# A change to a kernel

A Trainium2 kernel in raw Bass. Each change is traced through the code before it is run; then its result is given, and at the end why.

## The inputs

From the reference program:

~~~python
kernel_name = 'mk_prb_d1_jaxref_r8_287ab4'
~~~

The reference program's inputs, by name, type and shape:

~~~text
L0_attn_x: float32 [1, 2048, 128]
L0_attn_Wqkv: float32 [384, 128]
L0_attn_Wout: float32 [128, 128]
L0_attn_bout: float32 [128]
L0_ffn_wqkv: float32 [2, 128, 1536]
L0_ffn_q_scale: float32 [2, 64]
L0_ffn_k_scale: float32 [2, 64]
L0_ffn_wo: float32 [2, 512, 128]
L0_ffn_ln_g: float32 [2, 128]
L0_ffn_ln_b: float32 [2, 128]
L0_ffn_w1: float32 [2, 128, 682]
L0_ffn_b1: float32 [2, 682]
L0_ffn_w2: float32 [2, 341, 128]
L0_ffn_b2: float32 [2, 128]
~~~

## The kernel

This version passes the check below. Parts that the changes do not touch are left out, as marked.

~~~python
from contextlib import ExitStack
import numpy as np
import concourse.bass as bass
import concourse.mybir as mybir
from concourse.alu_op_type import AluOpType as ALU
F32 = mybir.dt.float32
F32R = mybir.dt.float32r
BF16 = mybir.dt.bfloat16
ACT = mybir.ActivationFunctionType
AX = mybir.AxisListType
P = 128
N = 2048
DIM = 128
TILES = N // P
LAYERS = 2
HEADS, DH = 8, 64
HALF = DH // 2
INNER = HEADS * DH
WINDOW = 64
CHUNKS = INNER // P
# ... lines 21 to 25 left out
SPANS = N // WIDE
MASKED = -1e30
PATCH, SHIFT = 20, 2
# ... lines 29 to 33 left out
A_STEP = 2 * BLOCK
# ... lines 35 to 37 left out
W_PART = 3 * INNER // W_PARTS
# ... lines 39 to 42 left out
def constants():
    half_idx = np.arange(0, DH, 2, dtype=np.float32)
    inv_freq = (1.0 / 10000.0 ** (half_idx / DH)).astype(np.float32)
    t = np.arange(N, dtype=np.float32)
    freqs = (t[:, None] * inv_freq[None, :]).astype(np.float32).astype(np.float64)
    base = (half_idx.astype(np.float64) + 0.4 * DH) / (1.4 * DH)
    scale = base[None, :] ** ((t.astype(np.float64)[:, None] - N // 2) / (WINDOW // 2))
    cos, sin = np.cos(freqs), np.sin(freqs)
    def table(parts):
        full = np.stack([np.concatenate(x, 1) for x in parts], 1).astype(np.float32)
        return np.ascontiguousarray(full.reshape(TILES, P, 2, DH).transpose(1, 0, 2, 3))
    qs, ks = scale * QK_SCALE, 1.0 / scale
    cos_t = table([(cos * qs, cos * qs), (cos * ks, cos * ks)])
    sin_t = table([(sin * qs, -sin * qs), (sin * ks, -sin * ks)])
    ident = np.eye(P, dtype=np.float32)
    i = np.arange(P)[:, None] % WINDOW
    j = np.arange(2 * WINDOW)[None, :]
    usual = np.where((j >= i) & (j <= i + WINDOW), 0.0, MASKED)
    first = np.where((j >= WINDOW) & (j <= i + WINDOW), 0.0, MASKED)
    own = np.where(np.arange(P)[:, None] < WINDOW, first, usual)
    mask = np.stack([np.tile(usual, (1, 4)), np.tile(own, (1, 4))], 1)
    center = ident - 1.0 / P
# ... lines 65 to 70 left out
    small = np.concatenate([ident, center, mean, value_mask, head_of], 1).astype(np.float32)
    masks = np.concatenate([ident, mask.reshape(P, -1)], 1).astype(np.float32)
# ... lines 73 to 78 left out
def after(eng, sem, count):
    if not isinstance(count, int) or count > 0:
        eng.wait_ge(sem, count)
def over_tiles(eng, step):
    for t in range(-1, TILES + 2):
        step(t, t % 2)
H_PARTS = [(slice(0, 64), 0), (slice(64, P), 1)]
def is_at(t, value):
    return isinstance(t, int) and t == value
def norm_span(t):
    first = TILES - 2
    return t - first if isinstance(t, int) and first <= t < first + SPANS - 1 else None
def there(t, count=TILES):
    return not isinstance(t, int) or 0 <= t < count
# ... lines 93 to 105 left out
def build(nc, x, a_wqkv_t, a_wout_t, wqkv, q_scale, k_scale, wo, w1, w2, vectors_d,
          cos_d, sin_d, small_d, masks_d, out):
    ctx = ExitStack()
    with ctx:
        def sb(name, shape, dt=F32):
            return ctx.enter_context(nc.sbuf_tensor(name, shape, dt))
        def sem(name):
            return ctx.enter_context(nc.semaphore(name))
        small = sb("small", [P, 4 * P + 4])
        ident, center_w, mean_w = small[:, 0:P], small[:, P:2 * P], small[:, 2 * P:3 * P]
# ... lines 116 to 118 left out
        cos_w = sb("cos_w", [P, TILES, 2, DH])
        sin_w = sb("sin_w", [P, TILES, 2, DH])
        qk_scale = sb("qk_scale", [P, LAYERS, 2, DH])
        a_wqkv_s = sb("a_wqkv_s", [P, 3 * DIM])
        a_wout_s = sb("a_wout_s", [P, DIM])
        wqkv_hi = sb("wqkv_hi", [P, LAYERS, 3 * INNER], F32R)
        wqkv_lo = sb("wqkv_lo", [P, LAYERS, 3 * INNER], F32R)
        wo_s = sb("wo_s", [P, LAYERS, CHUNKS, DIM])
        w1_hi = sb("w1_hi", [P, LAYERS, 2 * HID], F32R)
        w1_lo = sb("w1_lo", [P, LAYERS, 2 * HID], F32R)
        w_raw = sb("w_raw", [P, 3 * INNER])
# ... lines 130 to 135 left out
        x_raw = sb("x_raw", [P, TILES, DIM])
        xn_tok = sb("xn_tok", [P, TILES, DIM])
        stats = sb("stats", [P, TILES, 6])
        mv = sb("mv", [P, TILES, 2])
        ln0 = sb("ln0", [P, TILES])
        rstd0 = sb("rstd0", [P, TILES])
# ... lines 142 to 149 left out
        wqkv_raw = [x1_shift[:, 1:1 + 3 * INNER], w_raw[:]]
# ... lines 151 to 153 left out
        sq = sb("sq", [P, 2 * INNER])
        ss = sb("ss", [P, 2 * HEADS])
        ssc = sb("ssc", [P, 2 * HEADS])
        lnss = sb("lnss", [P, 2 * HEADS])
        rnorm = sb("rnorm", [P, 2 * HEADS])
        qkn = sb("qkn", [P, 2 * INNER])
        rot1 = sb("rot1", [P, 2 * INNER])
        rot2 = sb("rot2", [P, 2 * INNER])
        q_t = sb("q_t", [P, CHUNKS, P])
        k_t = [sb(f"k_t{i}", [P, CHUNKS, WINDOW + P]) for i in range(2)]
        v_tok = [sb(f"v_tok{i}", [P, INNER]) for i in range(2)]
        v_off = [sb(f"v_off{i}", [P, INNER]) for i in range(2)]
        neg_max = sb("neg_max", [P, 8])
        row_sum = sb("row_sum", [P, 8])
        row_inv = sb("row_inv", [P, 8])
# ... lines 169 to 178 stand in the diff
        sum_t = probs_n[:, 4:8, :].rearrange("p a k -> p (a k)")
        out_s = o_t
        flat = {name: b[:].rearrange("p a k -> p (a k)")
                for name, b in (("probs", probs), ("probs_n", probs_n), ("probs_t", probs_t[0]))}
        a_v = [b[0:4 * PATCH, 0:4 * DIM].rearrange("p (j d) -> p j d", j=4) for b in (flat["probs"], o_t)]
        a_pt = flat["probs"][0:4 * PATCH, WIDE:2 * WIDE]
        a_k = flat["probs_n"][:, 0:4 * A_WIN].rearrange("p (h c) -> p h c", h=4)
        a_x = flat["probs_n"][:, WIDE:WIDE + A_WIN]
        a_q = flat["probs_n"][:, WIDE + P:WIDE + P + A_WIN]
        a_rep = flat["probs_t"][:, 0:16 * PATCH].rearrange("p (j r i) -> p j r i", j=4, r=4)
        a_p = flat["probs_t"][:, 16 * PATCH:32 * PATCH].rearrange("p (h k) -> p h k", k=PATCH)
        a_pn = flat["probs_t"][:, 32 * PATCH:48 * PATCH].rearrange("p (h k) -> p h k", k=PATCH)
# ... lines 191 to 195 left out
        ps = ctx.enter_context(nc.psum_tensor("ps", [P, 8 * WIDE], F32))
        def bank(b, n=1):
            return ps[:, b * WIDE:(b + n) * WIDE]
        qk_ps = bank(0, 2)
        v_ps = bank(2)
        s_ps = [bank(3), bank(4)]
        ot_ps = bank(5)
        y_ps = ot_ps
        turn_ps = bank(6, 2)
# ... lines 205 to 229 left out
        h_split = sem("h_split")
# ... lines 231 to 259 left out
        patch_rest_done = sem("patch_rest_done")
        tables_done = sem("tables_done")
        b2_done = sem("b2_done")
        masks_done = sem("masks_done")
        qk_ready = sem("qk_ready")
        v_ready = sem("v_ready")
        sq_done = sem("sq_done")
# ... lines 267 to 275 stand in the diff
        v_off_in = sem("v_off_in")
        s_ready = sem("s_ready")
# ... lines 278 to 287 stand in the diff
        x1_shifted = sem("x1_shifted")
        cen_ready = sem("cen_ready")
        ln_sq_done = sem("ln_sq_done")
        var_ready = sem("var_ready")
        ln_log_done = sem("ln_log_done")
        ln_rstd_done = sem("ln_rstd_done")
        hn_scaled = sem("hn_scaled")
# ... lines 295 to 306 left out
        def _(sp):
# ... lines 308 to 313 left out
            sp.dma_start(cos_w[:], cos_d).then_inc(tab_in, 16)
            sp.dma_start(sin_w[:], sin_d).then_inc(tab_in, 16)
            for part, scale in enumerate((q_scale, k_scale)):
                sp.dma_start(qk_scale[:, :, part, :], scale.partition_broadcast(P)).then_inc(tab_in, 16)
# ... lines 318 to 325 left out
            def shift_values(n, parity):
                after(sp, v_evac, n + 1)
                sp.dma_start(v_off[parity][0:WINDOW, :], v_tok[1 - parity][WINDOW:P, :]).then_inc(v_off_in, 16)
                sp.dma_start(v_off[parity][WINDOW:P, :], v_tok[parity][0:WINDOW, :]).then_inc(v_off_in, 16)
            sp.wait_ge(zeroed, 8)
            for layer in range(LAYERS):
                def step(t, parity):
                    if there(t):
                        shift_values(t + layer * TILES, parity)
                over_tiles(sp, step)
                if layer < LAYERS - 1:
                    sp.wait_ge(rot_done, 2 * TILES * (layer + 1))
                    sp.dma_start(cos_w[:], cos_d).then_inc(tab_in, 16)
                    sp.dma_start(sin_w[:], sin_d).then_inc(tab_in, 16)
# ... lines 340 to 345 left out
        def _(pool):
# ... lines 347 to 350 left out
            pool.memset(v_tok[1][:], 0.0).then_inc(zeroed, 1)
# ... lines 352 to 357 left out
            for table in (cos_w, sin_w):
                for part in range(2):
                    pool.tensor_tensor(table[:, :, part, :], table[:, :, part, :],
                                       qk_scale[:, 0, part, :].unsqueeze(1).broadcast_to([P, TILES, DH]),
                                       ALU.mult).then_inc(tables_done, 1)
# ... lines 363 to 368 left out
            pool.wait_ge(tables_done, 4)
            pool.wait_ge(masks_done, 1)
            pool.wait_ge(xin0_done, SPANS)
            def split_input(layer, g):
                jj = SPANS * layer + g
                pool.wait_ge(h_rounded, 2 * jj + 2)
                for rows, at in H_PARTS:
                    span = slice(at + g * WIDE, at + (g + 1) * WIDE)
                    pool.tensor_tensor(h_lo[rows, span], xin[rows, 1 + g * WIDE:1 + (g + 1) * WIDE], h_hi[rows, span],
                                       ALU.subtract).then_inc(h_split, 1)
            def sum_rotated(n):
                after(pool, x1_shifted, 2 * n - 6)
                after(pool, rot_done, 2 * n + 2)
                for part in range(2):
                    after(pool, qkt_ready, 2 * n + (part - 1))
                    span = slice(part * INNER, (part + 1) * INNER)
# ... lines 385 to 399 stand in the diff
            for layer in range(LAYERS):
# ... lines 401 to 423 stand in the diff
                    pool.wait_ge(h_split, 2 * SPANS)
                    pool.wait_ge(w1_in, 16)
                    for other in range(LAYERS):
                        pool.tensor_copy(w1_hi[:, other, :], w1_raw[:, other, :]).then_inc(w1_split, 1)
                        pool.wait_ge(w1_split, 2 * other + 1)
                        pool.tensor_tensor(w1_lo[:, other, :], w1_raw[:, other, :], w1_hi[:, other, :],
                                           ALU.subtract).then_inc(w1_split, 1)
                    split_wqkv(1)
                    pool.tensor_copy(x_patch[:, PATCHED:N], xin[:, 1 + PATCHED:1 + N]).then_inc(patch_rest_done, 1)
# ... lines 433 to 439 stand in the diff
        @block.tensor
        def _(pe):
            def turn_input(g):
                pe.wait_ge(xn_done, 4 * g + 4)
                if g != 2:
                    after(pe, xin0_done, min(g, 2))
                for q in range(4):
                    mm = pe.transpose(t0_ps[g][:, q * P:(q + 1) * P], xn_tok[:, 4 * g + q, :], ident)
                mm.then_inc(xn_tr, 1)
            def input_tile(n):
                at = n % TILES * P
                return h_hi[:, at:at + P], h_lo[:, at:at + P]
# ... lines 452 to 457 stand in the diff
                                 (wqkv_hi[:, layer, span], wqkv_lo[:, layer, span]))
                mm.then_inc(qk_ready, 1)
            def turn_patch_probs(t):
                after(pe, a_pn_done, t + 1)
                for g in range(QUADS):
                    mm = pe.transpose(a_tp[0:4 * PATCH, g * P:(g + 1) * P],
                                      a_pn[:, 4 * g:4 * g + 4, :].rearrange("p h k -> p (h k)"), ident)
                mm.then_inc(a_tp_done, 1)
            def patch_scores(t):
                for j in range(4):
                    at = BLOCK * (j // 2) + j % 2
                    for g in range(QUADS):
                        mm = pe.matmul(a_s[32 * j:32 * j + 32, g, :],
# ... lines 471 to 473 left out
                mm.then_inc(a_s_done, 1)
            def weigh_patch_values(t, parity):
# ... lines 476 to 478 left out
                if is_at(t, 0):
                    pe.wait_ge(xin0_done, SPANS)
                for j in range(4):
                    for g in range(QUADS):
                        mm = pe.matmul(a_op[32 * j:32 * j + 32, 32 * g:32 * g + 32],
                                       a_pt[:, g * P + 32 * j:g * P + 32 * j + 32],
                                       a_v[parity][:, j, 32 * g:32 * g + 32], start=True, stop=True)
                mm.then_inc(a_op_done, 1)
# ... lines 487 to 492 left out
            def project_patch_values(t):
                after(pe, a_v_done, t)
                for j in range(4):
                    mm = pe.matmul(a_vr[0:4 * PATCH, j * DIM:(j + 1) * DIM],
                                   a_rep[:, j, :, :].rearrange("p r i -> p (r i)"),
                                   a_wqkv_s[:, 2 * DIM:3 * DIM], start=True, stop=True)
                mm.then_inc(a_vr_done, 1)
            def turn_patch_out(t):
                after(pe, a_o_done, t + 1)
                pe.transpose(a_op[:, P:2 * P], a_o[:], ident).then_inc(a_ot_done, 1)
            def patch_step(t, parity):
# ... lines 504 to 507 left out
                if is_at(t, 1):
# ... lines 509 to 537 left out
            project_qk(0, 1)
            pe.wait_ge(a_out_done, A_STEPS)
            pe.wait_ge(masks_done, 1)
            pe.wait_ge(w_in, 16)
            for layer in range(LAYERS):
                def project_v(n):
                    after(pe, v_evac, n)
# ... lines 545 to 553 stand in the diff
                    mm.then_inc(qkt_ready, 1)
# ... lines 555 to 561 stand in the diff
                            for g in range(2):
                                rows = slice(64 * g, 64 * g + 64)
                                mm = pe.matmul(s_ps[g][w * WINDOW:(w + 1) * WINDOW, c * P:(c + 1) * P],
                                               q_t[rows, c, w * WINDOW:(w + 1) * WINDOW],
                                               k_t[parity][rows, c, w * WINDOW:w * WINDOW + P],
# ... lines 567 to 592 stand in the diff
                        mm = pe.matmul(y_ps[:, 0:P], wo_s[:, layer, c, :], o_t[:, c * P:(c + 1) * P],
                                       start=(c == 0), stop=(c == CHUNKS - 1))
                    mm.then_inc(y_ready, 1)
                def centered(j):
                    jj = SPANS * layer + j
# ... lines 598 to 603 stand in the diff
                    pe.matmul(cen_ps[j % 2], center_w, x1_shift[:, j * WIDE:(j + 1) * WIDE],
                              start=True, stop=True).then_inc(cen_ready, 1)
                def variance(j):
                    jj = SPANS * layer + j
                    after(pe, ln_sq_done, jj + 1)
                    after(pe, ln_log_done, jj)
                    pe.matmul(var_ps, mean_w, ln_sq, start=True, stop=True).then_inc(var_ready, 1)
                def step(t, parity):
                    n = t + layer * TILES
# ... lines 613 to 615 left out
                        scores(n, parity, mask)
                    if there(t - 2):
                        project_out(n - 2)
                    if j is not None:
                        centered(j)
                    if there(t + 2) and not is_at(t, -1):
                        project_qk(layer, n + 2)
# ... lines 623 to 639 stand in the diff
                if layer == LAYERS - 1:
                    pe.wait_ge(patch_rest_done, 1)
                def turn_out(j):
                    after(pe, x2_done, SPANS * layer + j + 1)
                    after(pe, out_done, j)
                    for q in range(4):
                        mm = pe.transpose(tr_ps[:, q * P:(q + 1) * P], sum_t[:, q * P:(q + 1) * P], ident)
                    mm.then_inc(tr_ready, 1)
                def span(j):
                    jj = j + SPANS * layer
                    early = early_tile(layer, j)
                    after(pe, hn_split, 2 * jj + 2)
                    for c, (at, size) in enumerate(HID_PARTS):
# ... lines 653 to 657 left out
                        if is_at(j, 1) and c == 1:
# ... lines 659 to 661 left out
                        if is_at(j, 1) and c == 0:
                            centered(SPANS - 1)
                        if early is not None and c == 1:
# ... lines 665 to 667 left out
                            project_qk(layer + 1, TILES * (layer + 1) + early)
# ... lines 669 to 673 left out
                    for c, (at, size) in enumerate(HID_PARTS):
                        after(pe, hh_done, 3 * jj + (c + 1))
                        mm = pe.matmul(ffn_ps, w2_s[0:size, layer, c, :], hh[c][0:size, :],
                                       start=(c == 0 and layer < LAYERS - 1), stop=(c == 2))
                    mm.then_inc(ffn_ready, 1)
# ... lines 679 to 683 left out
        def _(act):
# ... lines 685 to 710 left out
            def patch_step(t, parity):
# ... lines 712 to 725 left out
                if t in (0, 1):
                    if t == 0:
                        act.wait_ge(wqkv_in[0], 16)
                    round_part(0, t * W_PART)
                if 2 <= t < 2 + SPANS:
                    round_input(0, t - 2)
                if t in (4, 5):
# ... lines 733 to 743 stand in the diff
                    act.wait_ge(const_in, 16)
                    input_rstd(0)
                    take_input(0)
                    input_rstd(1)
                if t == 0:
                    input_rstd(2)
                    input_rstd(3)
# ... lines 751 to 755 left out
                if t == A_STEPS:
                    norms(0)
            over_patches(act, patch_step, in_front)
            inverse_norms(0)
            norms(1)
            for layer in range(LAYERS):
                def take_v(n, parity):
                    after(act, v_ready, n + 1)
                    after(act, v_off_in, 32 * n)
                    act.copy(v_tok[parity][:], v_ps).then_inc(v_evac, 1)
                def take_q(n):
                    after(act, qkt_ready, 2 * n + 1)
                    act.copy(q_t[:], turn_ps[:, 0:INNER].rearrange("p (c q) -> p c q", c=CHUNKS)).then_inc(qkt_evac, 1)
                k_new = turn_ps[:, INNER:].rearrange("p (c k) -> p c k", c=CHUNKS)
                def take_k(n, parity):
                    after(act, qkt_ready, 2 * n + 2)
                    act.copy(k_t[parity][:, :, WINDOW:], k_new).then_inc(qkt_evac, 1)
                def pass_k_on(parity, layers_last):
                    if layers_last:
                        act.memzero(k_t[1 - parity][:, :, 0:WINDOW]).then_inc(qkt_evac, 1)
                    else:
# ... lines 777 to 783 stand in the diff
                                           bias=neg_max[:, k:k + 1], accum_out=row_sum[:, k:k + 1])
                    e.then_inc(probs_done, 1)
                def take_probs(n, parity):
# ... lines 787 to 795 stand in the diff
                    jj = SPANS * layer + j
                    after(act, cen_ready, jj + 1)
                    after(act, ss_done, 2 * TILES * (layer + 1))
                    after(act, var_ready, jj)
                    act.activation(ln_sq, cen_ps[j % 2], ACT.Square).then_inc(ln_sq_done, 1)
                def norm_rstd(j):
                    jj = SPANS * layer + j
                    after(act, var_ready, jj + 1)
                    act.activation(ln_log, var_ps, ACT.Ln, bias=eps_s[:, 0:1]).then_inc(ln_log_done, 1)
                    after(act, ln_log_done, jj + 1)
                    after(act, rot_summed, 2 * TILES * (layer + 1))
                    after(act, hn_scaled, jj - 1)
                    act.activation(ln_rstd[j % 2], ln_log, ACT.Exp, scale=-0.5).then_inc(ln_rstd_done, 1)
                def step(t, parity):
                    n = t + layer * TILES
                    j = norm_span(t)
                    if there(t):
                        exps(n, 0)
# ... lines 814 to 836 stand in the diff
                act.preload_act_table_set("gelu_and_others")
                if layer == 0:
                    act.wait_ge(fw_in, 16 * 5)
                def span(j):
                    jj = j + SPANS * layer
                    early = early_tile(layer, j)
                    for c, (at, size) in enumerate(HID_PARTS):
# ... lines 844 to 849 left out
                        if is_at(j, 1) and c == 0:
                            square(SPANS - 1)
                    if early is not None:
                        norms(TILES * (layer + 1) + early)
                    if early is not None or is_at(j, 1):
                        act.preload_act_table_set("natural_log_exp_and_others")
                        if is_at(j, 1):
                            norm_rstd(SPANS - 1)
                        elif early == 0:
                            inverse_norms(TILES * (layer + 1) + early)
# ... lines 860 to 864 left out
        def _(dve):
# ... lines 866 to 872 left out
            def stage_patches(t):
# ... lines 874 to 876 left out
                for s in range(SHIFT):
                    of = a_x[:, 0:A_STEP].rearrange("p (b i s) -> p b i s", b=2, s=SHIFT)[:, :, :, s]
                    dve.tensor_copy(a_rep.rearrange("p (b s) r i -> p b s r i", s=SHIFT)[:, :, s],
                                    of.unsqueeze(2).broadcast_to([P, 2, 4, PATCH])).then_inc(a_staged, 1)
            def patch_values(t, parity):
                after(dve, a_vr_done, t + 1)
                after(dve, a_op_done, t - 1)
                dve.tensor_tensor(a_v[parity], a_vr[0:4 * PATCH, :].rearrange("p (j d) -> p j d", j=4),
                                  value_mask[0:4 * PATCH, :].unsqueeze(1).broadcast_to([4 * PATCH, 4, DIM]),
                                  ALU.mult).then_inc(a_v_done, 1)
            def patch_differences(t):
# ... lines 888 to 892 left out
                dve.tensor_tensor(a_dif[:].rearrange("p (g h) k -> p g h k", g=4), s4,
                                  a_max[:].rearrange("p (g h) -> p g h", g=4).unsqueeze(3)
                                  .broadcast_to([P, 4, 4, PATCH]), ALU.subtract).then_inc(a_dif_done, 1)
            def put_patches(t):
                after(dve, a_ot_done, t + 1)
                blocks = PATCH_BLOCKS - 2 * (A_STEPS - 1) if is_at(t, A_STEPS - 1) else 2
                for s in range(SHIFT):
                    to = x_patch[:, cols(t * A_STEP, A_STEP)].rearrange("p (b i s) -> p b i s", b=2, s=SHIFT)
                    of = a_op[:, P:2 * P].rearrange("p (b s i) -> p b s i", b=2, s=SHIFT)
                    o = dve.tensor_copy(to[:, 0:blocks, :, s], of[:, 0:blocks, s, 0:PATCH])
                o.then_inc(a_out_done, 1)
            def patch_step(t, parity):
# ... lines 905 to 908 left out
                if there(t, A_STEPS):
# ... lines 910 to 914 left out
                    dve.reciprocal(a_inv[:], a_sum[:]).then_inc(a_inv_done, 1)
                if there(t - 1, A_STEPS):
                    after(dve, a_op_done, t)
                    dve.tensor_copy(a_o[:], a_op[:, 0:DIM]).then_inc(a_o_done, 1)
                if there(t, A_STEPS):
                    after(dve, a_inv_done, t + 1)
                    after(dve, a_tp_done, t)
                    dve.tensor_tensor(a_pn, a_p, a_inv[:].unsqueeze(2).broadcast_to([P, A_HEADS, PATCH]),
                                      ALU.mult).then_inc(a_pn_done, 1)
            def sum_squares(n):
# ... lines 925 to 944 stand in the diff
                                  qk_scale[:, layer, part, :].unsqueeze(1).broadcast_to([P, TILES, DH]),
                                  ALU.mult).then_inc(tables_done, 1)
            def normalize_input(g):
                dve.wait_ge(rstd0_done, g + 1)
                for t in range(4 * g, 4 * g + 4):
                    dve.tensor_scalar(xn_tok[:, t, :], x_raw[:, t, :], mv[:, t, 0:1], rstd0[:, t:t + 1],
                                      ALU.subtract, ALU.mult).then_inc(xn_done, 1)
            def in_front(t):
# ... lines 953 to 957 left out
                    dve.wait_ge(xin0_done, 1)
                if t == 0:
                    normalize_input(1)
                    input_stats(2)
                    input_stats(3)
                    normalize_input(2)
                    normalize_input(3)
# ... lines 965 to 990 stand in the diff
                                      ALU.add).then_inc(x1_done, 1)
                def normalize(j):
                    jj = SPANS * layer + j
                    span = slice(j * WIDE, (j + 1) * WIDE)
                    after(dve, ln_rstd_done, jj + 1)
                    dve.tensor_tensor(hn[:, span], cen_ps[j % 2], ln_rstd[j % 2], ALU.mult).then_inc(hn_scaled, 1)
                    after(dve, hn_scaled, jj + 1)
                    dve.tensor_scalar(hn[:, span], hn[:, span], vec_s[:, layer:layer + 1],
                                      vec_s[:, 2 + layer:3 + layer], ALU.mult, ALU.add).then_inc(hn_done, 1)
                def split_normalized(j):
                    jj = SPANS * layer + j
                    span = slice(j * WIDE, (j + 1) * WIDE)
                    after(dve, hn_done, jj + 1)
                    dve.tensor_copy(hn_hi[:, span], hn[:, span]).then_inc(hn_split, 1)
                    after(dve, hn_split, 2 * jj + 1)
                    dve.tensor_tensor(hn_lo[:, span], hn[:, span], hn_hi[:, span], ALU.subtract).then_inc(hn_split, 1)
                def step(t, parity):
# ... lines 1008 to 1028 stand in the diff
                if layer == 0:
                    dve.wait_ge(fw_in, 16 * 5)
                over_tiles(dve, step)
                if layer == LAYERS - 1:
                    dve.tensor_tensor(b2_out[:], vec_s[:, 5:6], vec_s[:, 6:7], ALU.add).then_inc(b2_done, 1)
                    dve.wait_ge(b2_done, 1)
                def put_out(j):
# ... lines 1036 to 1040 left out
                def span(j):
                    jj = j + SPANS * layer
                    early = early_tile(layer, j)
                    for c, (at, size) in enumerate(HID_PARTS):
                        after(dve, gelu_done, 3 * jj + (c + 1))
                        after(dve, lin_ready, 3 * jj + (c + 1))
                        after(dve, ffn_ready, jj)
                        dve.scalar_tensor_tensor(hh[c][0:size, :], lin_ps[c % 2][0:size, :],
                                                 b1_s[0:size, layer, 0, c:c + 1], gelu_s[c % 2][0:size, :],
                                                 ALU.add, ALU.mult).then_inc(hh_done, 1)
                        if layer < LAYERS - 1 and j == 0 and c > 0:
                            scale_table(layer + 1, cos_w, c - 1)
                        if layer < LAYERS - 1 and j == 1 and c < 2:
# ... lines 1054 to 1062 stand in the diff
                        put_out(j - 1)
                    after(dve, ffn_ready, jj + 1)
                    if layer < LAYERS - 1:
                        dve.scalar_tensor_tensor(xin[:, cols(j * WIDE + 1, WIDE)], ffn_ps,
# ... lines 1067 to 1073 stand in the diff
                    if is_at(j, 1):
                        normalize(SPANS - 1)
                for j in range(SPANS):
                    span(j)
                if layer == LAYERS - 1:
                    put_out(SPANS - 1)
def kernel(**inputs):
# ... lines 1081 to 1106 left out
~~~

## The check

Each version is built for the chip and then run in the instruction-level simulator with its race detector on. The run must end, and the outputs must be finite and agree with the reference within bounds. A version can fail by a data race, a semaphore race, a deadlock, NaN or inf, wrong values, a read of memory that it has not written, or a refusal by the build. The simulator fills memory that was never written with NaN and refuses most reads of bytes that still belong to an earlier tile.

## Change 1, to the kernel above

~~~diff
--- before.py
+++ after.py
@@ -169,10 +169,11 @@
         probs = sb("probs", [P, 8, P])
         probs_n = sb("probs_n", [P, 8, P])
         probs_t = [sb("probs_t", [P, 8, P]), w_raw[:, 0:8 * P].rearrange("p (a k) -> p a k", a=8)]
+        o_tok = sb("o_tok", [P, INNER])
         o_t = sb("o_t", [P, INNER])
         def halves(tensor):
             return [tensor[:, 0:WIDE], tensor[:, WIDE:2 * WIDE]]
-        (ln_sq, ln_log), ln_rstd = halves(sq), halves(rot2)
+        (ln_sq, ln_log), ln_rstd = halves(sq), halves(rot1)
         gelu_s = v_off
         hh = probs[:].rearrange("p a k -> p (a k)").rearrange("p (a k) -> p a k", k=WIDE)
         hh = [hh[:, 0, :], hh[:, 1, :], probs_n[:, 0:4, :].rearrange("p a k -> p (a k)")]
@@ -267,9 +268,9 @@
         ss_done = sem("ss_done")
         lnss_done = sem("lnss_done")
         rnorm_done = sem("rnorm_done")
-        qkn_done = sem("qkn_done")
         rot_done = sem("rot_done")
         rot_summed = sem("rot_summed")
+        rot_scaled = sem("rot_scaled")
         qkt_ready = sem("qkt_ready")
         qkt_evac = sem("qkt_evac")
         v_evac = sem("v_evac")
@@ -278,10 +279,11 @@
         max_done = sem("max_done")
         probs_done = sem("probs_done")
         inv_done = sem("inv_done")
-        probs_n_done = sem("probs_n_done")
         pt_ready = sem("pt_ready")
         pt_evac = [sem(f"pt_evac{g}") for g in range(2)]
         ot_ready = sem("ot_ready")
+        o_scaled = sem("o_scaled")
+        o_turned = sem("o_turned")
         ot_evac = sem("ot_evac")
         y_ready = sem("y_ready")
         x1_done = sem("x1_done")
@@ -385,15 +387,15 @@
                     to, first, second = (b[:, span].rearrange("p (h s d) -> p h s d", h=HEADS, s=2)
                                          for b in (qkn, rot1, rot2))
                     pool.tensor_tensor(to, first, second[:, :, ::-1, :], ALU.add).then_inc(rot_summed, 1)
-            def normalize(n, g):
-                after(pool, x1_shifted, 2 * n - 4)
-                after(pool, inv_done, 2 * n + (g + 1))
-                after(pool, pt_ready, 2 * n + (g - 1))
-                pool.tensor_tensor(probs_n[:, 4 * g:4 * g + 4, :], probs[:, 4 * g:4 * g + 4, :],
-                                   row_inv[:, 4 * g:4 * g + 4].unsqueeze(2).broadcast_to([P, 4, P]),
-                                   ALU.mult).then_inc(probs_n_done, 1)
+            def scale_rotated(n):
+                after(pool, rnorm_done, n + 1)
+                for part in range(2):
+                    after(pool, rot_summed, 2 * n + (part + 1))
+                    of = qkn[:, part * INNER:(part + 1) * INNER].rearrange("p (h d) -> p h d", d=DH)
+                    pool.tensor_tensor(of, of, rnorm[:, part * HEADS:(part + 1) * HEADS].unsqueeze(2)
+                                       .broadcast_to([P, HEADS, DH]), ALU.mult).then_inc(rot_scaled, 1)
             def shift_x1(n, t, ended):
-                after(pool, probs_n_done, ended)
+                after(pool, rot_scaled, ended)
                 after(pool, x1_done, n + 1)
                 pool.tensor_copy(x1_shift[0:64, cols(t * P, P)], x1[0:64, cols(t * P, P)]).then_inc(x1_shifted, 1)
                 pool.tensor_copy(x1_shift[64:P, cols(t * P + 1, P)], x1[64:P, cols(t * P, P)]).then_inc(x1_shifted, 1)
@@ -401,23 +403,25 @@
                 n0 = layer * TILES
                 def step(t, parity):
                     n = t + n0
-                    if there(t + 1) and not is_at(t, -1):
+                    if there(t + 1) and (layer == 0 or t >= 0):
                         sum_rotated(n + 1)
-                    if there(t):
-                        for g in range(2):
-                            normalize(n, g)
+                        scale_rotated(n + 1)
                     if layer > 0 and t == 0:
-                        pool.wait_ge(probs_n_done, 2 * n + 2)
+                        pool.wait_ge(rot_scaled, 2 * n + 4)
                         split_input(layer, SPANS - 1)
                         pool.wait_ge(h_split, 2 * SPANS * (layer + 1))
                     if there(t - 2):
-                        shift_x1(n - 2, t - 2, 2 * n + 2 if there(t) else 2 * (n0 + TILES))
+                        shift_x1(n - 2, t - 2, 2 * n + 4 if there(t + 1) else 2 * (n0 + TILES))
                 if layer > 0:
                     pool.wait_ge(tables_done, 4 * (layer + 1))
-                    for g in range(SPANS - 1):
+                    for g in range(SPANS - 2):
                         split_input(layer, g)
+                    pool.wait_ge(h_split, 2 * SPANS * (layer + 1) - 4)
+                    sum_rotated(n0)
+                    scale_rotated(n0)
+                    pool.wait_ge(rot_scaled, 2 * n0 + 2)
+                    split_input(layer, SPANS - 2)
                     pool.wait_ge(h_split, 2 * SPANS * (layer + 1) - 2)
-                    sum_rotated(n0)
                 if layer == 0:
                     for g in range(SPANS):
                         split_input(layer, g)
@@ -433,7 +437,6 @@
                     pool.wait_ge(w1_split, 2 * LAYERS)
                     pool.wait_ge(wqkv_split, LAYERS)
                     pool.wait_ge(patch_rest_done, 1)
-                    sum_rotated(0)
                 over_tiles(pool, step)
                 if layer < LAYERS - 1:
                     pool.wait_ge(x1_shifted, 2 * (n0 + TILES))
@@ -452,6 +455,7 @@
             def project_qk(layer, n):
                 pe.wait_ge(h_split, 2 * (n // (TILES // SPANS)) + 2)
                 after(pe, rot_done, 2 * n)
+                after(pe, sq_done, n)
                 for part in range(2):
                     span = slice(part * INNER, (part + 1) * INNER)
                     mm = matmul3(pe, qk_ps[:, span], input_tile(n),
@@ -545,9 +549,9 @@
                     span = slice(2 * INNER, 3 * INNER)
                     matmul3(pe, v_ps, input_tile(n),
                             (wqkv_hi[:, layer, span], wqkv_lo[:, layer, span])).then_inc(v_ready, 1)
-                def turn(n, part):
-                    after(pe, qkt_evac, 3 * n)
-                    after(pe, rot_summed, 2 * n + (part + 1))
+                def turn(n, part, first):
+                    after(pe, pt_evac[part], n if first else n - 1)
+                    after(pe, rot_scaled, 2 * n + (part + 1))
                     for c in range(CHUNKS):
                         at = part * INNER + c * P
                         mm = pe.transpose(turn_ps[:, at:at + P], qkn[:, at:at + P], ident)
@@ -555,7 +559,7 @@
                 def scores(n, parity, mask):
                     after(pe, qkt_evac, 3 * n + 2)
                     for g in range(2):
-                        after(pe, pt_evac[g], n)
+                        after(pe, probs_done, 2 * n)
                         pe.matmul(s_ps[g], ident_bf, mask, start=True, stop=False, skip_group_check=True)
                     for c in range(CHUNKS):
                         for w in range(2):
@@ -567,26 +571,32 @@
                                                start=False, stop=True, skip_group_check=True)
                                 if c == CHUNKS - 1 and w == 1:
                                     mm.then_inc(s_ready, 1)
-                def turn_probs(n, g):
-                    after(pe, probs_n_done, 2 * n + (g + 1))
-                    for cw in range(4):
-                        mm = pe.transpose(s_ps[g][:, cw * P:(cw + 1) * P], probs_n[:, 4 * g + cw, :], ident)
+                def turn_probs(n, g, last):
+                    after(pe, probs_done, 2 * n + (g + 1))
+                    after(pe, pt_evac[g], n)
+                    if not last:
+                        after(pe, qkt_evac, 3 * n + (4 if g == 0 else 6))
+                    for k in range(4):
+                        mm = pe.transpose(turn_ps[:, (4 * g + k) * P:(4 * g + k + 1) * P], probs[:, 4 * g + k, :], ident)
                     mm.then_inc(pt_ready, 1)
                 def weigh_values(n, parity):
                     after(pe, pt_evac[0], n + 1)
                     after(pe, pt_evac[1], n + 1)
                     after(pe, v_off_in, 32 * n + 32)
                     after(pe, x1_done, n)
+                    for w in range(2):
+                        v = (v_off if w == 0 else v_tok)[parity]
+                        for k in range(HEADS):
+                            head = (2 * (k % CHUNKS) + k // CHUNKS) * DH
+                            mm = pe.matmul(ot_ps[w * WINDOW:(w + 1) * WINDOW, head:head + DH],
+                                           probs_t[parity][:, k, w * WINDOW:(w + 1) * WINDOW],
+                                           v[:, head:head + DH], start=True, stop=True)
+                    mm.then_inc(ot_ready, 1)
+                def turn_out_rows(n):
+                    after(pe, o_scaled, n + 1)
                     for c in range(CHUNKS):
-                        for w in range(2):
-                            v = (v_off if w == 0 else v_tok)[parity]
-                            for h in range(2):
-                                head = (2 * c + h) * DH
-                                mm = pe.matmul(ot_ps[64 * h:64 * h + 64, c * P + w * WINDOW:c * P + (w + 1) * WINDOW],
-                                               v[:, head:head + DH],
-                                               probs_t[parity][:, 4 * h + c, w * WINDOW:(w + 1) * WINDOW],
-                                               start=True, stop=True)
-                    mm.then_inc(ot_ready, 1)
+                        mm = pe.transpose(ot_ps[:, c * P:(c + 1) * P], o_tok[:, c * P:(c + 1) * P], ident)
+                    mm.then_inc(o_turned, 1)
                 def project_out(n):
                     after(pe, ot_evac, n + 1)
                     for c in range(CHUNKS):
@@ -598,6 +608,7 @@
                     last_tile = TILES * layer + 4 * j + 3
                     after(pe, x1_shifted, 2 * last_tile + 2)
                     after(pe, rot_done, 2 * TILES * (layer + 1))
+                    after(pe, sq_done, TILES * (layer + 1))
                     if j > 0:
                         after(pe, v_evac, TILES * (layer + 1))
                     after(pe, hn_scaled, jj - 1)
@@ -623,17 +634,16 @@
                     if there(t - 1):
                         weigh_values(n - 1, 1 - parity)
                     if there(t + 1):
-                        turn(n + 1, 0)
+                        turn(n + 1, 0, t == -1)
+                        project_v(n + 1)
+                        turn(n + 1, 1, t == -1)
+                    if there(t - 1):
+                        turn_out_rows(n - 1)
                     if there(t):
-                        turn_probs(n, 0)
-                    if there(t + 1):
-                        turn(n + 1, 1)
-                    if there(t):
-                        turn_probs(n, 1)
+                        turn_probs(n, 0, t == TILES - 1)
+                        turn_probs(n, 1, t == TILES - 1)
                     if j is not None:
                         variance(j)
-                    if there(t + 1):
-                        project_v(n + 1)
                 over_tiles(pe, step)
                 if layer == 0:
                     pe.wait_ge(fw_in, 16 * 5)
@@ -733,11 +743,13 @@
                     round_part(1, (t - 4) * W_PART)
             def norms(n):
                 after(act, qk_ready, n + 1)
+                after(act, ss_done, 2 * n)
                 act.activation(sq[:], qk_ps, ACT.Square).then_inc(sq_done, 1)
             def inverse_norms(n):
                 after(act, ss_done, 2 * n + 2)
                 act.activation(lnss[:], ssc[:], ACT.Ln, scale=LN_SHIFT).then_inc(lnss_done, 1)
                 after(act, lnss_done, n + 1)
+                after(act, rot_scaled, 2 * n)
                 act.activation(rnorm[:], lnss[:], ACT.Exp, scale=-0.5, bias=eps_s[:, 1:2]).then_inc(rnorm_done, 1)
             def in_front(t):
                 if t == -1:
@@ -777,7 +789,8 @@
                         act.copy(k_t[1 - parity][:, :, 0:WINDOW], k_new[:, :, WINDOW:]).then_inc(qkt_evac, 1)
                 def exps(n, g):
                     after(act, max_done, 2 * n + (g + 1))
-                    after(act, probs_n_done, 2 * n + (g - 1))
+                    after(act, pt_ready, 2 * n + (g - 1))
+                    after(act, inv_done, n)
                     for cw in range(4):
                         k = 4 * g + cw
                         e = act.activation(probs[:, k, :], s_ps[g][:, cw * P:(cw + 1) * P], ACT.Exp,
@@ -787,9 +800,9 @@
                     after(act, pt_ready, 2 * n + 2)
                     after(act, ot_ready, n - 1)
                     act.copy(probs_t[parity][:, 4:8, :],
-                             s_ps[1].rearrange("p (c k) -> p c k", c=4)).then_inc(pt_evac[1], 1)
+                             turn_ps[:, INNER:].rearrange("p (c k) -> p c k", c=4)).then_inc(pt_evac[1], 1)
                 def take_o(n):
-                    after(act, ot_ready, n + 1)
+                    after(act, o_turned, n + 1)
                     after(act, y_ready, n)
                     act.copy(o_t[:], ot_ps).then_inc(ot_evac, 1)
                 def square(j):
@@ -814,23 +827,22 @@
                         exps(n, 1)
                     if j is not None:
                         square(j)
-                    if there(t + 2) and not is_at(t, -1):
-                        norms(n + 2)
                     if there(t + 1):
                         take_q(n + 1)
                         take_k(n + 1, 1 - parity)
-                    if there(t + 2):
-                        inverse_norms(n + 2)
+                        pass_k_on(1 - parity, is_at(t, TILES - 2))
+                    if there(t + 2) and not is_at(t, -1):
+                        norms(n + 2)
+                    if there(t - 1):
+                        take_o(n - 1)
                     if there(t):
                         take_probs(n, parity)
-                    if there(t + 1):
-                        pass_k_on(1 - parity, is_at(t, TILES - 2))
-                    if there(t - 1):
-                        take_o(n - 1)
                     if j is not None:
                         norm_rstd(j)
                     if there(t + 1):
                         take_v(n + 1, 1 - parity)
+                    if there(t + 2):
+                        inverse_norms(n + 2)
                     if layer > 0 and t == -1:
                         round_input(layer, SPANS - 1)
                 over_tiles(act, step)
@@ -925,20 +937,16 @@
                 after(dve, sq_done, n + 1)
                 dve.reduce_sum(ss[:], sq[:].rearrange("p (h d) -> p h d", d=DH), AX.X).then_inc(ss_done, 1)
                 after(dve, ss_done, 2 * n + 1)
+                after(dve, lnss_done, n)
                 dve.tensor_scalar(ssc[:], ss[:], NORM_FLOOR_SQ, None, ALU.max).then_inc(ss_done, 1)
-            def unit(n):
-                after(dve, rnorm_done, n + 1)
-                of = qk_ps.rearrange("p (h d) -> p h d", d=DH)
-                dve.tensor_tensor(of, of, rnorm[:].unsqueeze(2).broadcast_to([P, 2 * HEADS, DH]),
-                                  ALU.mult).then_inc(qkn_done, 1)
-            def rotate(n, t):
-                after(dve, qkn_done, n + 1)
+            def rotate(n, t, table):
+                to = rot1 if table is cos_w else rot2
+                after(dve, qk_ready, n + 1)
                 after(dve, rot_summed, 2 * n)
-                for to, table in ((rot1, cos_w), (rot2, sin_w)):
-                    dve.tensor_tensor(to[:].rearrange("p (a h d) -> p a h d", a=2, d=DH),
-                                      qk_ps.rearrange("p (a h d) -> p a h d", a=2, d=DH),
-                                      table[:, t, :, :].unsqueeze(2).broadcast_to([P, 2, HEADS, DH]),
-                                      ALU.mult).then_inc(rot_done, 1)
+                dve.tensor_tensor(to[:].rearrange("p (a h d) -> p a h d", a=2, d=DH),
+                                  qk_ps.rearrange("p (a h d) -> p a h d", a=2, d=DH),
+                                  table[:, t, :, :].unsqueeze(2).broadcast_to([P, 2, HEADS, DH]),
+                                  ALU.mult).then_inc(rot_done, 1)
             def scale_table(layer, table, part):
                 after(dve, tab_in, 64 + 32 * layer)
                 dve.tensor_tensor(table[:, :, part, :], table[:, :, part, :],
@@ -965,26 +973,34 @@
                 if t == 1:
                     dve.wait_ge(xin0_done, 2)
                 if t == A_STEPS:
+                    dve.wait_ge(tables_done, 4)
+                    rotate(0, 0, cos_w)
+                    rotate(0, 0, sin_w)
                     sum_squares(0)
             over_patches(dve, patch_step, in_front)
-            unit(0)
             put_patches(A_STEPS - 1)
-            dve.wait_ge(tables_done, 4)
-            rotate(0, 0)
             sum_squares(1)
             for layer in range(LAYERS):
                 def maxima(n, g):
                     after(dve, s_ready, 2 * n + (g + 1))
                     dve.tensor_reduce(neg_max[:, 4 * g:4 * g + 4], s_ps[g].rearrange("p (c k) -> p c k", c=4),
                                       AX.X, ALU.max, negate=True).then_inc(max_done, 1)
-                def invert(n, g):
-                    after(dve, probs_done, 2 * n + (g + 1))
-                    dve.reciprocal(row_inv[:, 4 * g:4 * g + 4], row_sum[:, 4 * g:4 * g + 4]).then_inc(inv_done, 1)
+                def invert(n):
+                    after(dve, probs_done, 2 * n + 2)
+                    dve.reciprocal(row_inv[:], row_sum[:]).then_inc(inv_done, 1)
+                def scale_out(n):
+                    after(dve, ot_ready, n + 1)
+                    after(dve, inv_done, n + 1)
+                    after(dve, o_turned, n)
+                    o = ot_ps.rearrange("p (c h d) -> p c h d", c=CHUNKS, h=2)
+                    inv = row_inv[:].rearrange("p (h c) -> p c h", h=2)
+                    dve.tensor_tensor(o_tok[:].rearrange("p (c h d) -> p c h d", c=CHUNKS, h=2), o,
+                                      inv.unsqueeze(3).broadcast_to([P, CHUNKS, 2, DH]), ALU.mult).then_inc(o_scaled, 1)
                 def take_probs(n, parity):
                     after(dve, pt_ready, 2 * n + 1)
                     after(dve, ot_ready, n - 1)
                     dve.tensor_copy(probs_t[parity][:, 0:4, :],
-                                    s_ps[0].rearrange("p (c k) -> p c k", c=4)).then_inc(pt_evac[0], 1)
+                                    turn_ps[:, 0:INNER].rearrange("p (c k) -> p c k", c=4)).then_inc(pt_evac[0], 1)
                 def residual(n, t):
                     after(dve, y_ready, n + 1)
                     dve.tensor_tensor(x1[:, cols(t * P, P)], y_ps[:, 0:P], xin[:, cols(t * P + 1, P)],
@@ -1008,21 +1024,22 @@
                     n = t + layer * TILES
                     if there(t):
                         maxima(n, 0)
-                    if there(t):
-                        maxima(n, 1)
                     if there(t - 2):
                         residual(n - 2, t - 2)
                     if there(t):
-                        invert(n, 0)
+                        maxima(n, 1)
+                    if there(t + 2):
+                        rotate(n + 2, t + 2, cos_w)
+                    if there(t - 1):
+                        scale_out(n - 1)
+                    if there(t + 2):
+                        rotate(n + 2, t + 2, sin_w)
                     if there(t):
-                        invert(n, 1)
+                        take_probs(n, parity)
                     if there(t + 2) and not is_at(t, -1):
                         sum_squares(n + 2)
                     if there(t):
-                        take_probs(n, parity)
-                    if there(t + 2):
-                        unit(n + 2)
-                        rotate(n + 2, t + 2)
+                        invert(n)
                     if norm_span(t - 1) is not None:
                         normalize(norm_span(t - 1))
                         split_normalized(norm_span(t - 1))
@@ -1054,9 +1071,6 @@
                             scale_table(layer + 1, sin_w, c)
                         if is_at(j, 2) and c == 1:
                             split_normalized(SPANS - 1)
-                        if early == 1 and c == 0:
-                            dve.wait_ge(tables_done, 4 * (layer + 2))
-                            rotate(TILES * (layer + 1), 0)
                     if early is not None:
                         sum_squares(TILES * (layer + 1) + early)
                     if layer == LAYERS - 1 and there(j - 1, SPANS):
@@ -1067,7 +1081,9 @@
                                                  vec_s[:, 4 + layer:5 + layer], x1[:, cols(j * WIDE, WIDE)],
                                                  ALU.add, ALU.add).then_inc(x2_done, 1)
                         if early == 0:
-                            unit(TILES * (layer + 1))
+                            dve.wait_ge(tables_done, 4 * (layer + 2))
+                            rotate(TILES * (layer + 1), 0, cos_w)
+                            rotate(TILES * (layer + 1), 0, sin_w)
                     else:
                         dve.scalar_tensor_tensor(sum_t, ffn_ps, b2_out[:], x1[:, cols(j * WIDE, WIDE)],
                                                  ALU.add, ALU.add).then_inc(x2_done, 1)
~~~

### Trace

1. Hunks in order.
- `o_tok` [P,512] fp32 is added (2 KiB per partition), and `ln_rstd` moves from `rot2` to `rot1`.
- Semaphores: `qkn_done` and `probs_n_done` go; `rot_scaled`, `o_scaled` and `o_turned` come.
- Pool: `normalize` becomes `scale_rotated` on `qkn`; the layer prologue and `step` change.
- PE: `project_qk` and `centered` gain `sq_done`. `turn`, `scores` and `turn_probs` get new waits, and `turn_probs` moves to banks 6 and 7. `weigh_values` puts tokens on partitions, `turn_out_rows` is added, and `project_v` moves earlier.
- ACT: waits change in `norms`, `inverse_norms`, `exps` and `take_o`; `take_probs` has a new source; the order changes.
- DVE: `unit` goes, `rotate` is split by table, `invert` changes and `scale_out` is added. The front and the early tile also change.

2. Norm and rotation chain. Does dropping `unit` leave `qk_ps` unprotected? `rotate(n)` waits `qk_ready` n+1. The next write, `project_qk(n+1)`, waits `rot_done` 2n+2 and `sq_done` n+1, so both readers have finished. `sq` is rewritten after `ss_done` 2n, which covers both DVE operations of tile n-1. `ssc` waits `lnss_done` n. `rnorm` waits `rot_scaled` 2n, which is both Pool multiplies of n-1. `rot1` and `rot2` wait `rot_summed` 2n. All of these close.

3. `qkn`. `sum_rotated(n)` part p waits `qkt_ready` 2n+p-1, which is `turn(n-1,p)`. `scale_rotated` waits `rot_summed` 2n+p+1, then works in place on identical elements; PE waits `rot_scaled` 2n+p+1. The scale is one number per head, while rotation mixes only that head's halves, so the product is unchanged. `rnorm[:, part*8:...]` matches the `(a h d)` order.

4. Banks 6 and 7 now carry two tenants. PE order in step t is `turn(n+1,0)`, `project_v(n+1)`, `turn(n+1,1)`, `turn_out_rows(n-1)`, `turn_probs(n,0)`, `turn_probs(n,1)`. For n=5, `turn(6,g)` waits `pt_evac[g]` 5, so `take_probs(4)` is done. `turn_probs(5,0)` waits `qkt_evac` 19 = 18 + `take_q(6)`; g=1 waits 21, which covers `take_k` and `pass_k_on`. At t=-1 `first` asks for `pt_evac` n0, meaning all earlier tiles. On the last tile no turn intervenes, and `probs_done` comes from ACT after its older copies in a FIFO queue.

5. Does moving `pass_k_on(1 - parity)` forward overwrite keys still read? It writes `k_t[parity][:, :, 0:WINDOW]`, which `scores(n, parity)` reads. ACT ran `exps(n,1)` first, waiting `max_done` 2n+2. That in turn waits `s_ready` 2n+2, after the reads. `q_t` is covered the same way.

6. `s_ps`, `neg_max` and `probs`. `scores(n)` waits `probs_done` 2n, so `exps(n-1)` has released both score banks and `neg_max`. `exps(n,g)` waits `pt_ready` 2n+g-1, which is `turn_probs(n-1,g)`. `row_sum` is protected by `inv_done` n, now one increment per tile. `scale_out(n-1)` precedes `invert(n)` on DVE and waits `inv_done` n.

7. Bank 5. `weigh_values(n)` waits `x1_done` n, so the residual of n-1 has read `y_ps`. Then come `ot_ready`, `scale_out`, `o_scaled`, `turn_out_rows`, `o_turned`, `take_o`, `ot_evac` and `project_out`. `o_tok` is first written by `scale_out`, and rewriting waits `o_turned` n. Transposes run fp32 with fp32 `ident` into PSUM. The value matmuls are single start=True products over disjoint columns, so cleared bits lose nothing.

8. Head order. Probability k=4g+c goes to head 2(k%4)+k//4 = 2c+g. For k=5 that is head 3, columns 192:256. `inv` turns `(h c)` into c,h, giving index 4h+c=5 for head 3. After the transpose, chunk c has h,d on partitions and tokens on columns, as `project_out` takes it.

9. Values. `take_v(n+1)` overwrites `v_tok[1-parity]`; its `v_ready` comes after `weigh_values(n-1)` on PE. The Trainium skill's TensorE page states that matmuls complete in program order, so moving `project_v` is ordered. `v_off_in` 32(n+1) closes the DMA's read.

10. Can the new order deadlock? Middle step n: `rotate(n+2)` needs `rot_summed` 2n+4. Pool's `sum_rotated(n+1)` needs `rot_done` 2n+4, `qkt_ready` up to 2n+2 and `x1_shifted` 2n-4, all from step t-1. `scale_rotated(n+1)` needs `rnorm_done` n+2, produced by ACT at t-1. PE's `turn_out_rows(n-1)` waits on DVE, whose prior cosine rotation needs the `project_qk(n+2)` PE already issued and the `rot_summed` 2n+4 above. No cycle appears. `shift_x1` asks for 2n+4 after Pool has produced it; at t=15 it asks for 2(n0+16), also reached.

11. Start and layer change. DVE waits `tables_done` 4 from Pool, then rotates tile 0. `project_qk(0,1)` can follow. Pool writes `rot_scaled` only after `wqkv_split` and `w1_split` are waited, so `probs_t[1]` on `w_raw` comes later. In layer 1, `h_split` is 8+4=12 = 16-4, then tile 16, then 14. Tile 16's rotation waits `tables_done` 8, all supplied in spans 0 and 1. The body of `early_tile` is left out; the ACT branch `if is_at(j, 1) ... elif early == 0` implies early 0 is not span 1.

12. Does the `rot1` alias hurt? `norm_rstd` waits `rot_summed` 16 tiles × 2 per layer, and in the final steps `there(t + 2)` is false, so no rotation overwrites it. DVE's `normalize(SPANS - 1)` in span 1 belongs before the early rotation. Left-out patch aliases cannot be judged.

13. Unordered pair: for most tiles ACT `norms(n)` and DVE `rotate(n)` share only the wait on `qk_ready` and may read banks 0 and 1 together. The same bytes are only read, so no memory race in the ordinary sense exists. The Trainium skill's PSUM page, however, says reads by two engines in one bank and quadrant collide on silicon. Whether this check counts read against read is not shown, so this stays the open risk.

14. Space: growth is 2 KiB, and the total cannot be formed. The semaphore count rises by one.

15. Forecast: ownership, counts and layout close, so a pass is likeliest. The riskiest new access is the parallel read of `qk_ps`; the write after it is closed by `after(pe, sq_done, n)` with `rot_done`. If it fails, a bank conflict there comes first.

Verdict before the run: it passes the check (chance of passing: 77 in 100).

### Result

The version failed with a data race.

~~~text
PsumBankConflict: PSUM bank conflict (core 0): Activation READ(ps) and the earlier DVE READ(ps) both use PSUM bank 0, partitions 0-31, and nothing orders them: the earlier instruction is DVE instruction #129 and engine Activation is only synchronized with DVE instructions through #123.
Prior Instruction I-6009 : DVE TensorTensor wait:S[qk_ready]>=1 out=[dt.float32@rot2_set:[[1024, 128], [1, 1024]]] in=[dt.float32@ps_set:[[4096, 128], [1, 1024]], dt.float32@sin_w_set:[[2048, 128], [64, 2], [0, 8], [1, 64]]] op=AluOpType.mult  update:S[rot_done]++1
Current Instruction I-4453 : ACT Activation wait:S[qk_ready]>=1 out=[dt.float32@sq_set:[[1024, 128], [1, 1024]]] in=[dt.float32@ps_set:[[4096, 128], [1, 1024]], 0, 1, 0] func=ActivationFunctionType.Square  update:S[sq_done]++1
  F
~~~

## Trying a fix

Step 13 names this pair: DVE #129 is `rotate(0, 0, sin_w)`, Activation's instruction is `norms(0)`, both waiting `qk_ready` 1; synchronization reaches only DVE #123. `rotate` must wait `sq_done` n+1; the reverse wait would deadlock at tile 1. The message is cut after `F`.

~~~diff
--- before.py
+++ after.py
@@ -943,4 +943,5 @@
                 to = rot1 if table is cos_w else rot2
                 after(dve, qk_ready, n + 1)
+                after(dve, sq_done, n + 1)
                 after(dve, rot_summed, 2 * n)
                 dve.tensor_tensor(to[:].rearrange("p (a h d) -> p a h d", a=2, d=DH),
~~~

Both rotations of every tile now follow its square, and `project_qk` still waits for all three readers. In step t, `norms(n + 2)` needs `maxima(n, 1)` and the turns of tile n+1, none of which waits on the held rotation; `take_o(n - 1)` comes after `norms` on ACT. So no cycle appears, and no space or count changes. A second fault in left-out PSUM aliases or in the layer change remains possible. Chance of passing: 78 in 100.

The patched version passed the check.

The pass confirms that `sq_done` n+1 puts ACT's square ahead of both rotations and that the wait brings no deadlock; the patched version was not run on a chip. It cures the fault and gives up the overlap of `norms` with `rotate`, while the rest of the change stays. Calling `rotate` behind that tile's `sum_squares`, which already waits for `sq_done`, would also order the reads; that form was not run.

## Why change 1 failed

The deciding rule comes from the Trainium skill's PSUM page: two engines may not use one bank and quadrant at once, reads against reads included.

Before the change the chain `sq_done`, `ss_done`, `lnss_done`, `rnorm_done`, then `unit` and `qkn_done`, made DVE's rotation follow ACT's square. The change deleted `unit`. For tile 0 and the tiles of the middle steps it also moved `rotate` ahead of that tile's `sum_squares` on DVE, whose wait on `sq_done` would still have ordered the reads.

That page measured ScalarE-read with VectorE-read raising the error, with mostly wrong data. The same is to be expected on a chip whenever the reads overlap.

The trace in hindsight. Step 13 found the pair and cited the right rule, then left it as an "open risk" because "Whether this check counts read against read is not shown". The check's list of failures names a data race and does not say whether a bank conflict between two reads counts as one, so that sentence was true. The cited page includes reads against reads, however, so the rule and the missing wait together should have tipped the verdict to a failure.

Step 2 closed `qk_ps` after testing only the next write, `project_qk(n+1)`. It never asked what ordered the two readers once `unit` and its `rnorm_done` wait were gone. Step 15 rightly called this read the riskiest access and the write after it closed, but `sq_done` with `rot_done` on PE protects the write alone. Its forecast of a pass was the false part.

"For most tiles" in step 13 holds: in the failing version tile 1, and likely tiles 16 and 17 (the body of `early_tile` is left out), run `sum_squares` before `rotate` on DVE, which orders ACT's read first. Tile 0 has the reverse order, and so do the tiles of the middle steps. In the patched version the wait in `rotate` covers them all.

To carry over. When a change removes or moves a step that ordered two engines' reads of one PSUM bank and quadrant, check the order between the readers themselves as well as the order of both against the next write. A shared producer wait gives them none.
